# A change to a kernel

A Trainium2 kernel in Tile for eight cores. Each change is traced through the code before it is run; then its result is given, and at the end why.

## The inputs

From the reference program:

~~~python
kernel_name = 'mk_hybrid_d1_jaxref_r8_a47c65'
~~~

The reference program's inputs, by name, type and shape, before any split over the cores:

~~~text
L0_attn_a_hidden_states: bfloat16 [2, 512, 256]
L0_attn_a_w_qkv: bfloat16 [768, 256]
L0_attn_a_b_qkv: bfloat16 [768]
L0_attn_a_w_out: bfloat16 [256, 256]
L0_attn_a_b_out: bfloat16 [256]
L0_attn_b_q_kernel: bfloat16 [16, 256, 128]
L0_attn_b_kv_kernel: bfloat16 [2, 8, 256, 128]
L0_attn_b_out_kernel: bfloat16 [16, 128, 256]
L0_attn_b_q_norm_scale: bfloat16 [128]
L0_attn_b_k_norm_scale: bfloat16 [128]
L0_ffn_wg_router: bfloat16 [32, 256]
L0_ffn_w_gate: bfloat16 [32, 256, 176]
L0_ffn_w_up: bfloat16 [32, 256, 176]
L0_ffn_w_down: bfloat16 [32, 176, 256]
L0_ffn_ws_gate: bfloat16 [256, 352]
L0_ffn_ws_up: bfloat16 [256, 352]
L0_ffn_ws_down: bfloat16 [352, 256]
~~~

## The kernel

This version passes the check below. Parts that the changes do not touch are left out, as marked.

~~~python
import ml_dtypes
import numpy as np
import concourse.bass as bass
import concourse.tile as tile
from concourse import mybir
from concourse.libnrt import PhysicalAddress, get_dma_mask_from_physical, logical_to_physical_core_id
F32 = mybir.dt.float32
BF = mybir.dt.bfloat16
ACT = mybir.ActivationFunctionType
ALU = mybir.AluOpType
AX = mybir.AxisListType
GROUPS = [list(range(8))]
NEG = -1.0e30
# ... lines 14 to 17 left out
def _tables():
    frac = np.arange(0, 128, 2, dtype=np.float32) / 128
    ts = (10000.0 ** frac).astype(np.float32)
    ang = np.arange(0, 512, dtype=np.float32)[:, None] / ts[None, :]
    cos, sin = np.cos(ang), np.sin(ang)
    c = np.concatenate([cos, cos], 1).astype(np.float32)
    s = np.concatenate([-sin, sin], 1).astype(np.float32)
    t = np.arange(128)[:, None]
    u = np.arange(128)[None, :]
    own = np.where(u <= t, 0.0, NEG)
    halo = np.where(u > t, 0.0, NEG)
    first = np.full((128, 128), NEG)
    mask = np.stack([np.concatenate([halo if k else first, own], 1) for k in range(4)]).astype(np.float32)
    return c, s, mask
def kernel(tc: tile.TileContext, ins: dict, outs: list) -> None:
    nc = tc.nc
    out = outs[0]
    b16 = ml_dtypes.bfloat16
    x_in = ins["L0_attn_a_hidden_states"]
    cs, sn, mask_np = _tables()
    cst_d = nc.inline_tensor(np.concatenate([np.eye(128), np.triu(np.ones((128, 128)), 1)], 1).astype(b16), name="cst_iu")
    cT_d = nc.inline_tensor(np.ascontiguousarray(np.stack([cs.T, sn.T], 1)), name="cst_T")
    mask_d = nc.inline_tensor(mask_np.astype(b16), name="cst_mask")
    lt_np = (np.arange(8)[None, :] < np.arange(8)[:, None]).astype(b16)
    lt_d = nc.inline_tensor(np.ascontiguousarray(lt_np), name="cst_lt")
    with (
        tc.sbuf_pool(name="w", bufs=1) as W,
        tc.sbuf_pool(name="s", bufs=1) as S,
        tc.sbuf_pool(name="r", bufs=2) as R,
        tc.psum_pool(name="ps", bufs=7) as PS,
        tc.psum_pool(name="py", bufs=1) as PY,
    ):
        def ps32():
            return PS.tile([128, 512], F32, name="pb", tag="pb")
        def ps16():
            return PS.tile([128, 1024], BF, name="pb16", tag="pb")
        def table(name):
            nc.scalar.preload_act_table_set(name)
        EXPLN = "natural_log_exp_and_others"
        xb = W.tile([128, 4, 256], BF, name="xb")
        nc.sync.dma_start(out=xb[:], in_=x_in[0].rearrange("(k p) h -> p k h", p=128))
        cst = W.tile([128, 256], BF, name="cst")
        nc.scalar.dma_start(out=cst[:], in_=cst_d[:, :])
        ident, upper = cst[:, 0:128], cst[:, 128:256]
        wqkv = W.tile([128, 6, 256], BF, name="wqkv")
        qkv_r = ins["L0_attn_a_w_qkv"].rearrange("(k p) h -> p k h", p=128)
        nc.sync.dma_start(out=wqkv[:, 0:4, :], in_=qkv_r[:, 0:4, :])
        v8 = W.tile([8, 128], BF, name="v8")
        nc.scalar.dma_start(out=v8[0:6, :], in_=ins["L0_attn_a_b_qkv"].rearrange("(k p) -> k p", p=128))
        pid = nc.sync.partition_id()
        chunk = pid % 4
        xo = W.tile([128, 256], BF, name="xo")
        nc.sync.dma_start(out=xo[:], in_=x_in[0, bass.ds(chunk * 128, 128), :])
        nc.sync.dma_start(out=wqkv[:, 4:6, :], in_=qkv_r[:, 4:6, :])
        wo_a = W.tile([128, 2, 256], BF, name="wo_a")
        nc.sync.dma_start(out=wo_a[:], in_=ins["L0_attn_a_w_out"].rearrange("(k p) h -> p k h", p=128))
        bo_a = W.tile([1, 256], BF, name="bo_a")
        nc.scalar.dma_start(out=bo_a[:], in_=ins["L0_attn_a_b_out"].rearrange("(o h) -> o h", o=1))
        table(EXPLN)
        qn, kn = ins["L0_attn_b_q_norm_scale"], ins["L0_attn_b_k_norm_scale"]
        n4 = W.tile([4, 128], BF, name="n4")
        for i, v in enumerate((qn, kn)):
            v1 = v.rearrange("(o h) -> o h", o=1)
            nc.gpsimd.dma_start(out=n4[2 * i:2 * i + 1, :], in_=v1)
            nc.gpsimd.dma_start(out=n4[2 * i + 1:2 * i + 2, 0:64], in_=v1[:, 64:128])
            nc.gpsimd.dma_start(out=n4[2 * i + 1:2 * i + 2, 64:128], in_=v1[:, 0:64])
        wgr = W.tile([32, 256], BF, name="wgr")
        nc.sync.dma_start(out=wgr[:], in_=ins["L0_ffn_wg_router"][:, :])
        wsg = W.tile([128, 2, 352], BF, name="wsg")
        nc.sync.dma_start(out=wsg[:], in_=ins["L0_ffn_ws_gate"].rearrange("(p c) f -> p c f", c=2))
        wsu = W.tile([128, 2, 352], BF, name="wsu")
        nc.sync.dma_start(out=wsu[:], in_=ins["L0_ffn_ws_up"].rearrange("(p c) f -> p c f", c=2))
        wsd = W.tile([128, 3, 256], BF, name="wsd")
        nc.sync.dma_start(out=wsd[:, 0:2, :], in_=ins["L0_ffn_ws_down"][0:256, :].rearrange("(k p) d -> p k d", p=128))
        nc.sync.dma_start(out=wsd[0:96, 2, :], in_=ins["L0_ffn_ws_down"][256:352, :])
        ltr = W.tile([1, 8], BF, name="ltr")
        nc.sync.dma_start(out=ltr[:], in_=lt_d[bass.ds(pid, 1), :])
        eps5 = W.tile([128, 1], F32, name="eps5")
        nc.vector.memset(eps5[:], 1e-5)
        eps6 = W.tile([128, 1], F32, name="eps6")
        nc.vector.memset(eps6[:], 1e-6)
        lna = W.tile([128, 1], F32, name="lna")
# ... lines 100 to 105 stand in the diff
            wg.append(W.tile([128, 2, 8, 176], BF, name=f"wg{g}"))
            wu.append(W.tile([128, 2, 8, 176], BF, name=f"wu{g}"))
            wd.append(W.tile([128, 11, 256], BF, name=f"wd{g}"))
        wqk = W.tile([128, 24, 2, 128], BF, name="wqk")
        wqks = W.tile([128, 24, 2, 128], BF, name="wqks")
        wv = W.tile([128, 8, 2, 128], BF, name="wv")
        wob = W.tile([128, 16, 256], BF, name="wob")
# ... lines 113 to 131 stand in the diff
            nc.vector.bn_aggr(mv, st[:])
        def rstd(o, var_ap, eps, scale=1.0, bias=None):
            l = R.tile(list(o.shape), F32, name="lnv", tag=f"lnv{o.shape[-1]}")
            nc.scalar.activation(l[:], var_ap, ACT.Ln, bias=eps[:], scale=scale)
            if bias is None:
                nc.scalar.activation(o, l[:], ACT.Exp, scale=-0.5)
            else:
                nc.scalar.activation(o, l[:], ACT.Exp, scale=-0.5, bias=bias[:])
        def layernorm_stats(xap):
            mv = R.tile([128, 2], F32, name="mv", tag="mv")
            stats(mv[:], xap)
            rs = R.tile([128, 1], F32, name="rs", tag="rs")
            rstd(rs[:], mv[:, 1:2], eps5)
            return mv, rs
# ... lines 146 to 260 stand in the diff
            xT = F.tile([128, 4, 128], BF, name=f"xTf{tag}")
            p = ps16()
            for c in range(2):
                nc.tensor.transpose(p[:, c * 128:c * 128 + 128], xh[:, 0, c::2], ident)
            nc.vector.tensor_copy(xT[:, 0:2], p[:, 0:256].rearrange("p (k t) -> p k t", k=2))
# ... lines 266 to 275 stand in the diff
                    nc.tensor.matmul(lg[:, 0:32], xT[:, 2 * v + c, :], wgT[:, c, :], start=v + c == 0, stop=v + c == 2)
            lgs = F.tile([128, 32], F32, name=f"lgs{tag}")
            nc.vector.tensor_copy(lgs[:], lg[:, 0:32])
            m8 = F.tile([128, 8], F32, name=f"m8{tag}")
            nc.vector.max(m8[:], lgs[:])
            nm = F.tile([128, 1], F32, name=f"nmr{tag}")
            nc.vector.tensor_scalar_mul(nm[:], m8[:, 0:1], -1.0)
            sel = F.tile([128, 32], BF, name=f"sel{tag}")
            nc.vector.tensor_scalar(sel[:], lgs[:], m8[:, 5:6], None, ALU.is_ge)
            er = F.tile([128, 32], F32, name=f"er{tag}")
# ... lines 286 to 291 stand in the diff
            nc.vector.tensor_copy(cnt[:], p[0:1, 0:32])
            call = F.tile([1, 8, 32], BF, name=f"call{tag}")
            with tc.collective(replica_groups=GROUPS, shared_outs=[call[:]], sems=1) as cc:
                inc = cc.remote_dma_broadcast_einops(call[:], cnt[:], remote_sem=cc.sems[0], repeat="R p f -> S p R f")
                cc.wait_inc(cc.sems[0], inc, acquire=[call[:]])
            ew = F.tile([128, 32], F32, name=f"ew{tag}")
            es = F.tile([128, 1], F32, name=f"es{tag}")
            nc.vector.scalar_tensor_tensor(ew[:], lgs[:], m8[:, 5:6], er[:], ALU.is_ge, ALU.mult, accum_out=es[:])
# ... lines 300 to 367 stand in the diff
            p = ps16()
            for c in range(2):
                nc.tensor.transpose(p[:, c * 128:c * 128 + 128], xl[:, c::2], ident)
            xT = B.tile([128, 2, 128], BF, name="xTb")
            nc.vector.tensor_copy(xT[:], p[:, 0:256].rearrange("p (c t) -> p c t", c=2))
            kvo = B.tile([128, 2, 1024], BF, name="kvo")
            kvh = B.tile([128, 2, 1024], BF, name="kvh")
            qT = B.tile([128, 16, 128], BF, name="qT")
            rq = B.tile([128, 16], F32, name="rq")
            pss = PS.tile([128, 512], F32, name="pss", tag="pb")
            def proj(n4_):
                pa, pr = ps32(), ps32()
                for pt, w in ((pa, wqk), (pr, wqks)):
                    for i in range(4):
                        for c in range(2):
                            nc.tensor.matmul(pt[:, i * 128:i * 128 + 128], w[:, 4 * n4_ + i, c, :], xT[:, c, :], start=c == 0, stop=c == 1)
                sq = Q.tile([128, 512], BF, name="sq", tag="sq")
                nc.scalar.activation(sq[:], pa[:], ACT.Square)
                return pa, pr, sq
            def rope(pa, pr, tab, add_eng, o):
                ta = Q.tile([128, 4, 128], BF, name="ta", tag="ta")
                tb = Q.tile([128, 4, 128], BF, name="tb", tag="tb")
# ... lines 390 to 417 stand in the diff
                    rank = arm.logical % 8
                    dst = rank - rank % 4 + (rank + 1) % 4
                    peer = logical_to_physical_core_id(arm.logical - rank + dst, arm.node_id_4, trn_type="TRN2")
                    pa_ = PhysicalAddress.from_phys(peer)
                    cc.remote_dma(kvh[:], kvo[:], remote_sem=cc.sems[0], pid=pa_.pnc, routing_id=pa_.rid, dma_engine_mask=get_dma_mask_from_physical(arm.pa.phys, peer))
# ... lines 423 to 430 stand in the diff
            nmx = B.tile([128, 16], F32, name="nmx")
# ... lines 432 to 444 stand in the diff
                a, z = 2 * g, 2 * g + 2
                nc.vector.scalar_tensor_tensor(nmx[:, a:z], mxs[:, a:z], -1.0, rq[:, a:z], ALU.mult, ALU.mult)
                for i in range(2):
                    n = 2 * g + i
                    nc.scalar.activation(pb[:, i, :], sm_[:, i, :], ACT.Exp, bias=nmx[:, n:n + 1], scale=rq[:, n:n + 1], accum_out=sms[:, n:n + 1])
                P[g] = pb
            def norm(g):
                a, z = 2 * g, 2 * g + 2
                nc.vector.reciprocal(rcp[:, a:z], sms[:, a:z])
                nc.gpsimd.tensor_tensor(P[g][:], P[g][:], rcp[:, a:z].rearrange("p (i o) -> p i o", o=1).broadcast_to([128, 2, 256]), ALU.mult)
            def flip(g):
                pt = ps16()
                for i in range(2):
# ... lines 458 to 464 stand in the diff
                for t, vv in ((0, kvh), (1, kvo)):
                    nc.tensor.matmul(pe[:, 0:256], vv[:, 1, g * 128:g * 128 + 128], P[g][:, t * 256:t * 256 + 256], start=t == 0, stop=t == 1)
                nc.vector.tensor_copy(encT[:, 2 * g:2 * g + 2, :], pe[:, 0:256].rearrange("p (i t) -> p i t", i=2))
# ... lines 468 to 515 stand in the diff
~~~

## The check

Each version is built for the chip and then run in the instruction-level simulator with its race detector on. The run must end, and the outputs must be finite and agree with the reference within bounds. A version can fail by a data race, a semaphore race, a deadlock, NaN or inf, wrong values, a read of memory that it has not written, or a refusal by the build. The simulator fills memory that was never written with NaN and refuses most reads of bytes that still belong to an earlier tile. Tile gives a tile its slot at its first write; tiles of one tag take their slots in the order in which the code first writes them, while other ready work may be reordered; a deadlock over slots is found when the kernel is built.

## Change 1, to the kernel above

~~~diff
--- before.py
+++ after.py
@@ -100,6 +100,8 @@
         nc.vector.memset(lna[:], float(np.log(ASCALE)))
         ones = W.tile([128, 128], BF, name="ones")
         nc.vector.memset(ones[:], 1.0)
+        wones = W.tile([128, 512], BF, name="wones")
+        nc.vector.memset(wones[:], 1.0)
         wg, wu, wd = [], [], []
         wd_flat = ins["L0_ffn_w_down"].rearrange("e f d -> (e f) d")
         for g in range(4):
@@ -113,19 +115,29 @@
         cT = W.tile([128, 2, 128], F32, name="cT")
         mask = W.tile([128, 256], BF, name="mask")
         def load_ffn(G):
+            staged = []
             for g in range(4):
-                for w, key, eng in ((wg[g], "L0_ffn_w_gate", nc.gpsimd), (wu[g], "L0_ffn_w_up", nc.vector)):
+                for w, key in ((wg[g], "L0_ffn_w_gate"), (wu[g], "L0_ffn_w_up")):
                     st = G.tile([128, 8, 2, 176], BF, name="stg", tag="stg")
                     nc.sync.dma_start(out=st[:], in_=ins[key][8 * g:8 * g + 8].rearrange("e (p c) f -> p e c f", c=2))
-                    eng.tensor_copy(w[:], st[:].rearrange("p e c f -> p c e f"))
+                    if w is wg[g] and g:
+                        nc.gpsimd.tensor_copy(w[:], st[:].rearrange("p e c f -> p c e f"))
+                    else:
+                        nc.vector.tensor_copy(w[:], st[:].rearrange("p e c f -> p c e f"))
+                    yield
                 nc.sync.dma_start(out=wd[g][:], in_=wd_flat[1408 * g:1408 * (g + 1), :].rearrange("(p j) d -> p j d", j=11))
             kv = ins["L0_attn_b_kv_kernel"]
             nc.sync.dma_start(out=wqk[:, 16:24], in_=kv[0].rearrange("n (p c) h -> p n c h", c=2))
-            nc.sync.dma_start(out=wv[:], in_=kv[1].rearrange("n (p c) h -> p n c h", c=2))
-            nc.sync.dma_start(out=wqk[:, 0:16], in_=ins["L0_attn_b_q_kernel"].rearrange("n (p c) h -> p n c h", c=2))
             nc.sync.dma_start(out=cT[:], in_=cT_d[:, :, bass.ds(chunk * 128, 128)])
             nc.sync.dma_start(out=mask[:], in_=mask_d[bass.ds(chunk, 1), :, :].rearrange("o p f -> (o p) f"))
+            nc.sync.dma_start(out=wqk[:, 0:16], in_=ins["L0_attn_b_q_kernel"].rearrange("n (p c) h -> p n c h", c=2))
+            nc.sync.dma_start(out=wv[:], in_=kv[1].rearrange("n (p c) h -> p n c h", c=2))
             nc.sync.dma_start(out=wob[:], in_=ins["L0_attn_b_out_kernel"].rearrange("n h d -> h n d"))
+            yield
+        def warm(n, cols=512):
+            p = ps32()
+            for _ in range(n):
+                nc.tensor.matmul(p[:, 0:cols], ones[:], wones[:, 0:cols], start=True, stop=True)
         def stats(mv, xap):
             st = R.tile([128, 6], F32, name="bst", tag="bst")
             nc.vector.bn_stats(st[:], xap)
@@ -146,115 +158,115 @@
         def attention_a(A):
             xln = A.tile([128, 5, 256], BF, name="xln")
             mvo = A.tile([128, 2], F32, name="mvo")
+            mvb = A.tile([128, 4, 2], F32, name="mvb")
+            rso = A.tile([128, 1], F32, name="rso")
+            rsb = A.tile([128, 4], F32, name="rsb")
+            warm(8)
+            Mt = A.tile([128, 2, 256], BF, name="Mt")
+            pm = ps32()
+            for hc in range(2):
+                for oc in range(2):
+                    nc.tensor.matmul(pm[:, hc * 256:hc * 256 + 256], wqkv[:, oc, hc * 128:hc * 128 + 128], wqkv[:, 2 + oc, :], start=oc == 0, stop=oc == 1)
+            p8 = ps16()
+            nc.tensor.transpose(p8[:, 0:6], v8[0:6, :], ident[0:6, 0:6])
+            bqkv = A.tile([128, 6], BF, name="bqkv")
+            nc.scalar.copy(bqkv[:], p8[:, 0:6])
             stats(mvo[:], xo[:])
-            mvb = A.tile([128, 4, 2], F32, name="mvb")
-            for k in range(4):
-                stats(mvb[:, k, :], xb[:, k, :])
-            rso = A.tile([128, 1], F32, name="rso")
             rstd(rso[:], mvo[:, 1:2], eps5)
+            nc.scalar.copy(Mt[:], pm[:].rearrange("p (k h) -> p k h", k=2))
+            stats(mvb[:, 0, :], xb[:, 0, :])
+            stats(mvb[:, 1, :], xb[:, 1, :])
             nc.vector.tensor_scalar(xln[:, 4, :], xo[:], mvo[:, 0:1], rso[:], ALU.subtract, ALU.mult)
-            rsb = A.tile([128, 4], F32, name="rsb")
+            stats(mvb[:, 2, :], xb[:, 2, :])
+            stats(mvb[:, 3, :], xb[:, 3, :])
             rstd(rsb[:], mvb[:, :, 1], eps5)
-            for k in range(4):
-                eng = nc.gpsimd if k == 3 else nc.vector
-                eng.tensor_scalar(xln[:, k, :], xb[:, k, :], mvb[:, k, 0:1], rsb[:, k:k + 1], ALU.subtract, ALU.mult)
+            pb8 = ps32()
+            for hc in range(2):
+                for oc in range(2):
+                    nc.tensor.matmul(pb8[:, hc:hc + 1], wqkv[:, 2 + oc, hc * 128:hc * 128 + 128], bqkv[:, oc:oc + 1], start=oc == 0, stop=oc == 1)
+            bqk = A.tile([128, 2], F32, name="bqk")
+            nc.scalar.copy(bqk[:], pb8[:, 0:2])
+            woT = A.tile([128, 2, 256], BF, name="woT")
+            pw = ps16()
+            for oc in range(2):
+                for k in range(2):
+                    nc.tensor.transpose(pw[:, oc * 256 + k * 128:oc * 256 + k * 128 + 128], wo_a[:, k, oc * 128:oc * 128 + 128], ident)
+            nc.scalar.copy(woT[:], pw[:, 0:512].rearrange("p (k h) -> p k h", k=2))
+            warm(1)
             p = ps16()
             for hc in range(2):
                 nc.tensor.transpose(p[:, hc * 128:hc * 128 + 128], xln[:, 4, hc * 128:hc * 128 + 128], ident)
             xoT = A.tile([128, 2, 128], BF, name="xoT")
             nc.vector.tensor_copy(xoT[:], p[:, 0:256].rearrange("p (k t) -> p k t", k=2))
-            p8 = ps16()
-            nc.tensor.transpose(p8[:, 0:6], v8[0:6, :], ident[0:6, 0:6])
-            bqkv = A.tile([128, 6], BF, name="bqkv")
-            nc.scalar.copy(bqkv[:], p8[:, 0:6])
-            Mt = A.tile([128, 2, 256], BF, name="Mt")
-            p = ps32()
+            for k in range(4):
+                nc.vector.tensor_scalar(xln[:, k, :], xb[:, k, :], mvb[:, k, 0:1], rsb[:, k:k + 1], ALU.subtract, ALU.mult)
+            pq = ps32()
+            for h2 in range(2):
+                for hc in range(2):
+                    nc.tensor.matmul(pq[:, h2 * 128:h2 * 128 + 128], Mt[:, hc, h2 * 128:h2 * 128 + 128], xoT[:, hc, :], start=hc == 0, stop=hc == 1)
+            qm = A.tile([128, 2, 128], BF, name="qm")
+            for h2 in range(2):
+                nc.scalar.activation(qm[:, h2, :], pq[:, h2 * 128:h2 * 128 + 128], ACT.Identity, bias=bqk[:, h2:h2 + 1])
+            Nt = A.tile([128, 2, 256], BF, name="Nt")
+            pn = ps32()
             for hc in range(2):
                 for oc in range(2):
-                    nc.tensor.matmul(p[:, hc * 256:hc * 256 + 256], wqkv[:, oc, hc * 128:hc * 128 + 128], wqkv[:, 2 + oc, :], start=oc == 0, stop=oc == 1)
-            nc.scalar.copy(Mt[:], p[:].rearrange("p (k h) -> p k h", k=2))
-            p = ps32()
-            for hc in range(2):
-                for oc in range(2):
-                    nc.tensor.matmul(p[:, hc:hc + 1], wqkv[:, 2 + oc, hc * 128:hc * 128 + 128], bqkv[:, oc:oc + 1], start=oc == 0, stop=oc == 1)
-            bqk = A.tile([128, 2], F32, name="bqk")
-            nc.scalar.copy(bqk[:], p[:, 0:2])
-            p = ps32()
-            for h2 in range(2):
+                    nc.tensor.matmul(pn[:, hc * 256:hc * 256 + 256], wqkv[:, 4 + oc, hc * 128:hc * 128 + 128], woT[:, oc, :], start=oc == 0, stop=oc == 1)
+            xT = A.tile([128, 2, 4, 128], BF, name="xTa")
+            pt = [ps16(), ps16()]
+            for k in range(4):
                 for hc in range(2):
-                    nc.tensor.matmul(p[:, h2 * 128:h2 * 128 + 128], Mt[:, hc, h2 * 128:h2 * 128 + 128], xoT[:, hc, :], start=hc == 0, stop=hc == 1)
-            qm = A.tile([128, 2, 128], BF, name="qm")
-            for h2 in range(2):
-                if h2:
-                    nc.vector.tensor_scalar(qm[:, h2, :], p[:, h2 * 128:h2 * 128 + 128], bqk[:, h2:h2 + 1], None, ALU.add)
-                else:
-                    nc.scalar.activation(qm[:, h2, :], p[:, h2 * 128:h2 * 128 + 128], ACT.Identity, bias=bqk[:, h2:h2 + 1])
-            xT = A.tile([128, 2, 4, 128], BF, name="xTa")
-            for hc in range(2):
-                p = ps16()
-                for k in range(4):
-                    nc.tensor.transpose(p[:, k * 128:k * 128 + 128], xln[:, k, hc * 128:hc * 128 + 128], ident)
-                if hc:
-                    nc.vector.tensor_copy(xT[:, hc], p[:, 0:512].rearrange("p (k t) -> p k t", k=4))
-                else:
-                    nc.scalar.copy(xT[:, hc], p[:, 0:512].rearrange("p (k t) -> p k t", k=4))
+                    nc.tensor.transpose(pt[hc][:, k * 128:k * 128 + 128], xln[:, k, hc * 128:hc * 128 + 128], ident)
+            nc.scalar.copy(xT[:, 0], pt[0][:, 0:512].rearrange("p (k t) -> p k t", k=4))
+            nc.vector.tensor_copy(xT[:, 1], pt[1][:, 0:512].rearrange("p (k t) -> p k t", k=4))
             sc = ps32()
             for hc in range(2):
                 nc.tensor.matmul(sc[:], qm[:, hc, :], xT[:, hc].rearrange("p k t -> p (k t)"), start=hc == 0, stop=hc == 1)
+            nc.scalar.copy(Nt[:], pn[:].rearrange("p (k h) -> p k h", k=2))
             mx = A.tile([128, 1], F32, name="mx")
             nc.vector.reduce_max(mx[:], sc[:], axis=AX.X)
             nm = A.tile([128, 1], F32, name="nm")
             nc.vector.tensor_scalar_mul(nm[:], mx[:], -1.0 / 16)
+            vn = A.tile([128, 4, 256], BF, name="vn")
+            pv = [ps32(), ps32()]
+            for k in range(4):
+                for hc in range(2):
+                    nc.tensor.matmul(pv[k // 2][:, (k % 2) * 256:(k % 2) * 256 + 256], xT[:, hc, k, :], Nt[:, hc, :], start=hc == 0, stop=hc == 1)
+            pc = ps32()
+            for oc in range(2):
+                nc.tensor.matmul(pc[:, 0:256], bqkv[:, 4 + oc:5 + oc].broadcast_to([128, 128]), woT[:, oc, :], start=oc == 0, stop=False)
+            nc.tensor.matmul(pc[:, 0:256], ones[0:1, :], bo_a[:], start=False, stop=True)
             pa = A.tile([128, 512], BF, name="pa")
             sm = A.tile([128, 1], F32, name="sm")
             nc.scalar.activation(pa[:], sc[:], ACT.Exp, bias=nm[:], scale=1.0 / 16, accum_out=sm[:])
-            woT = A.tile([128, 2, 256], BF, name="woT")
+            nc.scalar.copy(vn[:, 2:4, :], pv[1][:].rearrange("p (k h) -> p k h", k=2))
+            nc.vector.tensor_copy(vn[:, 0:2, :], pv[0][:].rearrange("p (k h) -> p k h", k=2))
+            x0 = A.tile([128, 256], F32, name="x0")
+            nc.vector.tensor_tensor(x0[:], xo[:], pc[:, 0:256], ALU.add)
             p = ps16()
-            for oc in range(2):
-                for k in range(2):
-                    nc.tensor.transpose(p[:, oc * 256 + k * 128:oc * 256 + k * 128 + 128], wo_a[:, k, oc * 128:oc * 128 + 128], ident)
-            nc.scalar.copy(woT[:], p[:, 0:512].rearrange("p (k h) -> p k h", k=2))
-            Nt = A.tile([128, 2, 256], BF, name="Nt")
-            p = ps32()
-            for hc in range(2):
-                for oc in range(2):
-                    nc.tensor.matmul(p[:, hc * 256:hc * 256 + 256], wqkv[:, 4 + oc, hc * 128:hc * 128 + 128], woT[:, oc, :], start=oc == 0, stop=oc == 1)
-            nc.scalar.copy(Nt[:], p[:].rearrange("p (k h) -> p k h", k=2))
-            p = ps32()
-            for oc in range(2):
-                nc.tensor.matmul(p[:, 0:256], bqkv[:, 4 + oc:5 + oc].broadcast_to([128, 128]), woT[:, oc, :], start=oc == 0, stop=False)
-            nc.tensor.matmul(p[:, 0:256], ones[0:1, :], bo_a[:], start=False, stop=True)
-            x0 = A.tile([128, 256], F32, name="x0")
-            nc.vector.tensor_tensor(x0[:], xo[:], p[:, 0:256], ALU.add)
-            vn = A.tile([128, 4, 256], BF, name="vn")
-            for k2 in range(2):
-                p = ps32()
-                for i in range(2):
-                    for hc in range(2):
-                        nc.tensor.matmul(p[:, i * 256:i * 256 + 256], xT[:, hc, 2 * k2 + i, :], Nt[:, hc, :], start=hc == 0, stop=hc == 1)
-                nc.scalar.copy(vn[:, 2 * k2:2 * k2 + 2, :], p[:].rearrange("p (k h) -> p k h", k=2))
+            for c in range(2):
+                nc.tensor.transpose(p[:, c * 32:c * 32 + 32], wgr[:, c::2], ident[0:32, 0:32])
+            nc.tensor.transpose(p[:, 64:68], n4[:, :], ident[0:4, 0:4])
+            warm(2)
+            wgT = S.tile([128, 2, 32], BF, name="wgT")
+            nc.vector.tensor_copy(wgT[:], p[:, 0:64].rearrange("p (c e) -> p c e", c=2))
+            nsc = S.tile([128, 4], F32, name="nsc")
+            nc.vector.tensor_copy(nsc[:], p[:, 64:68])
             rc = A.tile([128, 1], F32, name="rc")
-            nc.vector.reciprocal(rc[:], sm[:])
             p = ps16()
             for k in range(4):
                 nc.tensor.transpose(p[:, k * 128:k * 128 + 128], pa[:, k * 128:k * 128 + 128], ident)
             paT = A.tile([128, 4, 128], BF, name="paT")
             nc.vector.tensor_copy(paT[:], p[:, 0:512].rearrange("p (k t) -> p k t", k=4))
+            nc.vector.reciprocal(rc[:], sm[:])
             p = ps32()
             for k in range(4):
                 nc.tensor.matmul(p[:, 0:256], paT[:, k, :], vn[:, k, :], start=k == 0, stop=k == 3)
             x1 = S.tile([128, 256], F32, name="x1")
             nc.vector.scalar_tensor_tensor(x1[:], p[:, 0:256], rc[:], x0[:], ALU.mult, ALU.add)
-            p = ps16()
-            for c in range(2):
-                nc.tensor.transpose(p[:, c * 32:c * 32 + 32], wgr[:, c::2], ident[0:32, 0:32])
-            nc.tensor.transpose(p[:, 64:68], n4[:, :], ident[0:4, 0:4])
-            wgT = S.tile([128, 2, 32], BF, name="wgT")
-            nc.vector.tensor_copy(wgT[:], p[:, 0:64].rearrange("p (c e) -> p c e", c=2))
-            nsc = S.tile([128, 4], F32, name="nsc")
-            nc.vector.tensor_copy(nsc[:], p[:, 64:68])
             return x1, wgT, nsc
-        def ffn(F, x, wgT, tag, last):
+        def ffn(F, x, wgT, tag, last, stage):
+            warm(4)
             mv, rs = layernorm_stats(x[:])
             xh = F.tile([128, 2, 256], BF, name=f"xh{tag}")
             nc.vector.tensor_scalar(xh[:, 0, :], x[:], mv[:, 0:1], rs[:], ALU.subtract, ALU.mult)
@@ -266,10 +278,43 @@
             xn = F.tile([128, 256], F32, name=f"xn{tag}")
             nc.vector.tensor_scalar(xn[:], x[:], mv[:, 0:1], rs[:], ALU.subtract, ALU.mult)
             nc.vector.tensor_tensor(xh[:, 1, :], xn[:], xh[:, 0, :], ALU.subtract)
+            y = PY.tile([128, 256], F32, name="y", tag="y")
+            hs = F.tile([128, 3, 128], BF, name=f"hs{tag}")
+            hh = [F.tile([128, 11, 128], BF, name=f"h{g}_{tag}") for g in range(4)]
+            wb = F.tile([128, 4, 128], BF, name=f"wb{tag}")
+            def block_mm(g, b):
+                js = range(4 * b, min(4 * b + 4, 11))
+                pg, pu = ps32(), ps32()
+                for pt, w in ((pg, wg[g]), (pu, wu[g])):
+                    for i, j in enumerate(js):
+                        for c in range(2):
+                            nc.tensor.matmul(pt[:, i * 128:i * 128 + 128], w[:, c, :, :].rearrange("p e f -> p (e f)")[:, j::11], xT[:, c, :], start=c == 0, stop=c == 1)
+                return g, b, len(js), pg, pu
+            def block_act(g, b, m, pg, pu):
+                n = m * 128
+                sg = R.tile([128, 512], BF, name="sg", tag="sg")
+                nc.scalar.activation(sg[:, 0:n], pg[:, 0:n], ACT.Silu)
+                nc.vector.tensor_tensor(hh[g][:, 4 * b:4 * b + m, :], sg[:, 0:n].rearrange("p (k t) -> p k t", t=128), pu[:, 0:n].rearrange("p (k t) -> p k t", t=128), ALU.mult)
+            def weigh(g, a, z):
+                nc.vector.tensor_tensor(hh[g][:, a:z], hh[g][:, a:z], wb[:, g:g + 1, :].broadcast_to([128, z - a, 128]), ALU.mult)
+            def down(g, lo, hi, js=range(11), first=False, end=False):
+                for j in js:
+                    nc.tensor.matmul(y[:, lo:hi], hh[g][:, j, :], wd[g][:, j, lo:hi], start=first and j == 0, stop=end and j == 10)
+            def down_shared(lo, hi, end):
+                for k in range(3):
+                    n = 128 if k < 2 else 96
+                    nc.tensor.matmul(y[:, lo:hi], hs[0:n, k, :], wsd[0:n, k, lo:hi], start=False, stop=end and k == 2)
+            pg, pu = ps32(), ps32()
+            for k in range(3):
+                n = 128 if k < 2 else 96
+                for pt, w in ((pg, wsg), (pu, wsu)):
+                    for c in range(2):
+                        nc.tensor.matmul(pt[0:n, k * 128:k * 128 + 128], w[:, c, k * 128:k * 128 + n], xT[:, c, :], start=c == 0, stop=c == 1)
             p = ps16()
             for c in range(2):
                 nc.tensor.transpose(p[:, c * 128:c * 128 + 128], xh[:, 1, c::2], ident)
             nc.vector.tensor_copy(xT[:, 2:4], p[:, 0:256].rearrange("p (k t) -> p k t", k=2))
+            warm(1, 256)
             lg = ps32()
             for v in range(2):
                 for c in range(2):
@@ -286,6 +331,7 @@
             zs = F.tile([128, 1], F32, name=f"zs{tag}")
             nc.scalar.activation(er[:], lgs[:], ACT.Exp, bias=nm[:], accum_out=zs[:])
             table("silu_and_others")
+            b0 = block_mm(0, 0)
             p = ps32()
             nc.tensor.matmul(p[0:1, 0:32], ones[:, 0:1], sel[:], start=True, stop=True)
             cnt = F.tile([1, 32], BF, name=f"cnt{tag}")
@@ -300,68 +346,67 @@
             nc.vector.scalar_tensor_tensor(es[:], zs[:], 1e-20, es[:], ALU.mult, ALU.add)
             nc.vector.reciprocal(es[:], es[:])
             nc.vector.tensor_scalar(ew[:], ew[:], es[:], None, ALU.mult)
+            sg = R.tile([128, 512], BF, name="sg", tag="sg")
+            for (n, lo, hi) in ((128, 0, 2), (96, 2, 3)):
+                nc.scalar.activation(sg[0:n, lo * 128:hi * 128], pg[0:n, lo * 128:hi * 128], ACT.Silu)
+                nc.vector.tensor_tensor(hs[0:n, lo:hi, :].rearrange("p k t -> p (k t)"), sg[0:n, lo * 128:hi * 128], pu[0:n, lo * 128:hi * 128], ALU.mult)
+            b1 = block_mm(0, 1)
+            block_act(*b0)
+            b2 = block_mm(0, 2)
+            block_act(*b1)
+            next(stage, None)
+            next(stage, None)
+            b0 = block_mm(1, 0)
+            block_act(*b2)
             pp = ps32()
             nc.tensor.matmul(pp[:, 0:32], upper, sel[:], start=True, stop=False)
             for r in range(8):
                 nc.tensor.matmul(pp[:, 0:32], ltr[0:1, r:r + 1].broadcast_to([1, 128]), call[:, r, :], start=False, stop=r == 7)
             ww = F.tile([128, 32, 16], BF, name=f"ww{tag}")
             nc.vector.scalar_tensor_tensor(ww[:], pp[:, 0:32].rearrange("p (e o) -> p e o", o=1).broadcast_to([128, 32, 16]), float(CAP), ew[:].rearrange("p (e o) -> p e o", o=1).broadcast_to([128, 32, 16]), ALU.is_lt, ALU.mult)
-            wb = F.tile([128, 4, 128], BF, name=f"wb{tag}")
-            p = ps32()
+            b1 = block_mm(1, 1)
+            block_act(*b0)
+            pw = ps32()
             for g in range(4):
-                nc.tensor.matmul(p[:, g * 128:g * 128 + 128], ww[:, 8 * g:8 * g + 8, :].rearrange("p e o -> p (e o)"), ident, start=True, stop=True)
-            nc.vector.tensor_copy(wb[:], p[:].rearrange("p (g t) -> p g t", g=4))
-            y = PY.tile([128, 256], F32, name="y", tag="y")
-            hs = F.tile([128, 3, 128], BF, name=f"hs{tag}")
-            hh = [F.tile([128, 11, 128], BF, name=f"h{g}_{tag}") for g in range(4)]
-            def shared():
-                pg, pu = ps32(), ps32()
-                for k in range(3):
-                    n = 128 if k < 2 else 96
-                    for pt, w in ((pg, wsg), (pu, wsu)):
-                        for c in range(2):
-                            nc.tensor.matmul(pt[0:n, k * 128:k * 128 + 128], w[:, c, k * 128:k * 128 + n], xT[:, c, :], start=c == 0, stop=c == 1)
-                sg = R.tile([128, 512], BF, name="sg", tag="sg")
-                for (n, lo, hi) in ((128, 0, 2), (96, 2, 3)):
-                    nc.scalar.activation(sg[0:n, lo * 128:hi * 128], pg[0:n, lo * 128:hi * 128], ACT.Silu)
-                    nc.vector.tensor_tensor(hs[0:n, lo:hi, :].rearrange("p k t -> p (k t)"), sg[0:n, lo * 128:hi * 128], pu[0:n, lo * 128:hi * 128], ALU.mult)
-            def gateup(g):
-                for j0 in (0, 4, 8):
-                    js = range(j0, min(j0 + 4, 11))
-                    n = len(js) * 128
-                    pg, pu = ps32(), ps32()
-                    for pt, w in ((pg, wg[g]), (pu, wu[g])):
-                        for j in js:
-                            for c in range(2):
-                                nc.tensor.matmul(pt[:, (j - j0) * 128:(j - j0) * 128 + 128], w[:, c, :, :].rearrange("p e f -> p (e f)")[:, j::11], xT[:, c, :], start=c == 0, stop=c == 1)
-                    sg = R.tile([128, 512], BF, name="sg", tag="sg")
-                    nc.scalar.activation(sg[:, 0:n], pg[:, 0:n], ACT.Silu)
-                    nc.vector.tensor_tensor(hh[g][:, j0:j0 + len(js), :], sg[:, 0:n].rearrange("p (k t) -> p k t", t=128), pu[:, 0:n].rearrange("p (k t) -> p k t", t=128), ALU.mult)
-            def weigh(g):
-                nc.vector.tensor_tensor(hh[g][:], hh[g][:], wb[:, g:g + 1, :].broadcast_to([128, 11, 128]), ALU.mult)
-            def down(g, lo, hi, first=False, end=False):
-                for j in range(11):
-                    nc.tensor.matmul(y[:, lo:hi], hh[g][:, j, :], wd[g][:, j, lo:hi], start=first and j == 0, stop=end and j == 10)
-            def down_shared(lo, hi, end):
-                for k in range(3):
-                    n = 128 if k < 2 else 96
-                    nc.tensor.matmul(y[:, lo:hi], hs[0:n, k, :], wsd[0:n, k, lo:hi], start=False, stop=end and k == 2)
+                nc.tensor.matmul(pw[:, g * 128:g * 128 + 128], ww[:, 8 * g:8 * g + 8, :].rearrange("p e o -> p (e o)"), ident, start=True, stop=True)
+            nc.vector.tensor_copy(wb[:], pw[:].rearrange("p (g t) -> p g t", g=4))
+            weigh(0, 0, 11)
+            b2 = block_mm(1, 2)
+            block_act(*b1)
+            next(stage, None)
+            next(stage, None)
             hi = 128 if last else 256
-            shared()
-            for g in range(4):
-                gateup(g)
-                if g:
-                    down(g - 1, 0, hi, first=g == 1)
-                if g == 1:
+            down(0, 0, hi, first=True)
+            block_act(*b2)
+            weigh(1, 0, 11)
+            for g in (2, 3):
+                b0 = block_mm(g, 0)
+                if g == 2:
                     down_shared(0, hi, False)
-                weigh(g)
-            down(3, 0, hi, end=True)
+                b1 = block_mm(g, 1)
+                block_act(*b0)
+                down(g - 1, 0, hi, js=range(0, 6))
+                block_act(*b1)
+                b2 = block_mm(g, 2)
+                if g == 2:
+                    next(stage, None)
+                    next(stage, None)
+                weigh(g, 0, 8)
+                down(g - 1, 0, hi, js=range(6, 11))
+                block_act(*b2)
+                weigh(g, 8, 11)
             if last:
-                for g in range(4):
-                    down(g, 128, 256, first=g == 0)
+                down(0, 128, 256, first=True)
+                down(3, 0, hi, end=True)
+                down(1, 128, 256)
+                down(2, 128, 256)
+                down(3, 128, 256)
                 down_shared(128, 256, True)
+            else:
+                down(3, 0, hi, end=True)
             return y
         def attention_b(B, Q, x, nsc):
+            warm(6)
             mv, rs = layernorm_stats(x[:])
             xl = B.tile([128, 256], BF, name="xlb")
             nc.vector.tensor_scalar(xl[:], x[:], mv[:, 0:1], rs[:], ALU.subtract, ALU.mult)
@@ -390,28 +435,35 @@
                 nc.vector.tensor_tensor(ta[:], pa[:].rearrange("p (i t) -> p i t", i=4), tab[:, 0:1, :].broadcast_to([128, 4, 128]), ALU.mult)
                 nc.vector.tensor_tensor(tb[:], pr[:].rearrange("p (i t) -> p i t", i=4), tab[:, 1:2, :].broadcast_to([128, 4, 128]), ALU.mult)
                 add_eng.tensor_tensor(o, ta[:], tb[:], ALU.add)
-            def kproj(hf):
-                pa, pr, sq = proj(4 + hf)
-                p = ps32()
-                nc.tensor.matmul(p[:], ones[:], sq[:], start=True, stop=True)
-                rk = Q.tile([128, 512], F32, name="rk", tag="rk")
-                rstd(rk[:], p[:], eps6, 1.0 / 128)
-                kr = Q.tile([128, 4, 128], BF, name="kr", tag="kr")
-                rope(pa, pr, ck, nc.vector, kr[:])
-                nc.vector.tensor_tensor(kvo[:, 0, 512 * hf:512 * hf + 512], kr[:].rearrange("p i t -> p (i t)"), rk[:], ALU.mult)
-            def qproj(q4):
-                pa, pr, sq = proj(q4)
+            def qrope(q4, pa, pr, sq):
                 for i in range(4):
                     nc.tensor.matmul(pss[:, 4 * q4 + i:4 * q4 + i + 1], sq[:, i * 128:i * 128 + 128], ones[:, 0:1], start=True, stop=True)
                 rope(pa, pr, cq, nc.gpsimd, qT[:, 4 * q4:4 * q4 + 4, :])
-                rstd(rq[:, 4 * q4:4 * q4 + 4], pss[:, 4 * q4:4 * q4 + 4], eps6, 1.0 / 128, bias=lna)
-            kproj(0)
-            kproj(1)
-            for hf in range(2):
-                p = ps32()
-                for c in range(2):
-                    nc.tensor.matmul(p[:].rearrange("p (n h) -> p n h", h=128), xT[:, c, :], wv[:, 4 * hf:4 * hf + 4, c, :], start=c == 0, stop=c == 1)
-                nc.scalar.copy(kvo[:, 1, 512 * hf:512 * hf + 512], p[:])
+            def krms(p):
+                rk = Q.tile([128, 512], F32, name="rk", tag="rk")
+                rstd(rk[:], p[:], eps6, 1.0 / 128)
+                return rk
+            kr = [Q.tile([128, 4, 128], BF, name=f"kr{i}", tag=f"kr{i}") for i in range(2)]
+            k0 = proj(4)
+            k1 = proj(5)
+            rope(*k0[:2], ck, nc.vector, kr[0][:])
+            p0 = ps32()
+            nc.tensor.matmul(p0[:], ones[:], k0[2][:], start=True, stop=True)
+            rk0 = krms(p0)
+            rope(*k1[:2], ck, nc.vector, kr[1][:])
+            pv0 = ps32()
+            for c in range(2):
+                nc.tensor.matmul(pv0[:].rearrange("p (n h) -> p n h", h=128), xT[:, c, :], wv[:, 0:4, c, :], start=c == 0, stop=c == 1)
+            p1 = ps32()
+            nc.tensor.matmul(p1[:], ones[:], k1[2][:], start=True, stop=True)
+            rk1 = krms(p1)
+            pv1 = ps32()
+            for c in range(2):
+                nc.tensor.matmul(pv1[:].rearrange("p (n h) -> p n h", h=128), xT[:, c, :], wv[:, 4:8, c, :], start=c == 0, stop=c == 1)
+            nc.scalar.copy(kvo[:, 1, 0:512], pv0[:])
+            nc.scalar.copy(kvo[:, 1, 512:1024], pv1[:])
+            for hf, rk in ((0, rk0), (1, rk1)):
+                nc.vector.tensor_tensor(kvo[:, 0, 512 * hf:512 * hf + 512], kr[hf][:].rearrange("p i t -> p (i t)"), rk[:], ALU.mult)
             tick = B.tile([1, 8, 32], BF, name="tick")
             with tc.collective(replica_groups=GROUPS, shared_outs=[kvh[:], tick[:]], sems=2) as cc:
                 for arm in tc.SwitchCoreId([mybir.EngineType.Pool], n=256):
@@ -423,8 +475,11 @@
                 inc = cc.remote_dma_broadcast_einops(tick[:], cst[0:1, 0:32], remote_sem=cc.sems[1], repeat="R p f -> S p R f")
                 cc.wait_inc(cc.sems[0], 16, acquire=[kvh[:]])
                 cc.wait_inc(cc.sems[1], inc, acquire=[tick[:]])
-            for q4 in range(4):
-                qproj(q4)
+            q0 = proj(0)
+            q1 = proj(1)
+            qrope(0, *q0)
+            qrope(1, *q1)
+            rstd(rq[:, 0:8], pss[:, 0:8], eps6, 1.0 / 128, bias=lna)
             yb = PY.tile([128, 256], F32, name="yb", tag="y")
             encT = B.tile([128, 16, 128], BF, name="encT")
             mxs = B.tile([128, 16], F32, name="mxs")
@@ -432,13 +487,16 @@
             sms = B.tile([128, 16], F32, name="sms")
             rcp = B.tile([128, 16], F32, name="rcp")
             P = {}
-            def score(g):
+            def score_mm(g):
                 sp = ps32()
-                sm_ = Q.tile([128, 2, 256], F32, name="smk", tag="smk")
-                pb = Q.tile([128, 2, 256], BF, name="pbx", tag="pbx")
                 for i in range(2):
                     for t, kk in ((1, kvo), (0, kvh)):
                         nc.tensor.matmul(sp[:, i * 256 + t * 128:i * 256 + t * 128 + 128], qT[:, 2 * g + i, :], kk[:, 0, g * 128:g * 128 + 128], start=True, stop=True)
+                P[g] = sp
+            def softmax(g):
+                sp = P[g]
+                sm_ = Q.tile([128, 2, 256], F32, name="smk", tag="smk")
+                pb = Q.tile([128, 2, 256], BF, name="pbx", tag="pbx")
                 for i in range(2):
                     n = 2 * g + i
                     nc.vector.tensor_tensor_reduce(sm_[:, i, :], sp[:, i * 256:i * 256 + 256], mask[:], 1.0, NEG, ALU.add, ALU.max, mxs[:, n:n + 1])
@@ -458,7 +516,10 @@
                     for t in range(2):
                         nc.tensor.transpose(pt[:, (2 * t + i) * 128:(2 * t + i) * 128 + 128], P[g][:, i, t * 128:t * 128 + 128], ident)
                 pT = Q.tile([128, 512], BF, name="pT", tag="pT")
-                nc.scalar.copy(pT[:], pt[:, 0:512])
+                if g % 2:
+                    nc.vector.tensor_copy(pT[:], pt[:, 0:512])
+                else:
+                    nc.scalar.copy(pT[:], pt[:, 0:512])
                 P[g] = pT
             def value(g):
                 pe = ps32()
@@ -468,48 +529,59 @@
             def project(g):
                 for n in (2 * g, 2 * g + 1):
                     nc.tensor.matmul(yb[:], encT[:, n, :], wob[:, n, :], start=n == 0, stop=n == 15)
-            E = mybir.EngineType
-            with tc.manual_schedule(engines={E.PE, E.Activation, E.DVE}):
-                for s in range(12):
-                    if s < 8:
-                        score(s)
-                    if 1 <= s < 9:
-                        norm(s - 1)
-                    if 2 <= s < 10:
-                        flip(s - 2)
-                    if 3 <= s < 11:
-                        value(s - 3)
-                    if 4 <= s:
-                        project(s - 4)
+            for s in range(13):
+                if s < 8:
+                    score_mm(s)
+                if 1 <= s < 9:
+                    softmax(s - 1)
+                if s in (1, 2):
+                    qx = proj(s + 1)
+                    qrope(s + 1, *qx)
+                    if s == 2:
+                        rstd(rq[:, 8:16], pss[:, 8:16], eps6, 1.0 / 128, bias=lna)
+                if 2 <= s < 10:
+                    norm(s - 2)
+                if 3 <= s < 11:
+                    flip(s - 3)
+                if 4 <= s < 12:
+                    value(s - 4)
+                if 5 <= s:
+                    project(s - 5)
             return yb
-        with tc.sbuf_pool(name="a", bufs=1) as A, tc.sbuf_pool(name="g", bufs=2) as G:
-            load_ffn(G)
-            x1, wgT, nsc = attention_a(A)
-            for n0, n1 in ((16, 24), (0, 16)):
-                nc.gpsimd.tensor_copy(wqks[:, n0:n1, :, 0:64], wqk[:, n0:n1, :, 64:128])
-                nc.gpsimd.tensor_copy(wqks[:, n0:n1, :, 64:128], wqk[:, n0:n1, :, 0:64])
-            cq = W.tile([128, 2, 128], F32, name="cq")
-            ck = W.tile([128, 2, 128], F32, name="ck")
-            for i in range(2):
-                nc.gpsimd.tensor_scalar(cq[:, i, :], cT[:, i, :], nsc[:, i:i + 1], None, ALU.mult)
-                nc.gpsimd.tensor_scalar(ck[:, i, :], cT[:, i, :], nsc[:, 2 + i:3 + i], None, ALU.mult)
-            with tc.sbuf_pool(name="fa", bufs=1) as F:
-                y = ffn(F, x1, wgT, "A", False)
-                x2 = S.tile([128, 256], F32, name="x2")
-                nc.vector.tensor_tensor(x2[:], x1[:], y[:], ALU.add)
-            table(EXPLN)
-        with tc.sbuf_pool(name="b", bufs=1) as B, tc.sbuf_pool(name="q", bufs=3) as Q:
-            yb = attention_b(B, Q, x2, nsc)
-            x3 = S.tile([128, 256], F32, name="x3")
-            nc.vector.tensor_tensor(x3[:], x2[:], yb[:], ALU.add)
-        with tc.sbuf_pool(name="fb", bufs=1) as F:
-            y = ffn(F, x3, wgT, "B", True)
-            for h in range(2):
-                lo = 128 * h
-                x4 = F.tile([128, 128], BF, name=f"x4{h}")
-                nc.vector.tensor_tensor(x4[:], x3[:, lo:lo + 128], y[:, lo:lo + 128], ALU.add)
-                oall = F.tile([128, 8, 128], BF, name=f"oall{h}")
-                with tc.collective(replica_groups=GROUPS, shared_outs=[oall[:]], sems=1) as cc:
-                    inc = cc.remote_dma_broadcast_einops(oall[:], x4[:], remote_sem=cc.sems[0], repeat="R p f -> S p R f")
-                    cc.wait_inc(cc.sems[0], inc, acquire=[oall[:]])
-                nc.sync.dma_start(out=out.rearrange("b (k p) h -> p (b k) h", p=128)[:, :, lo:lo + 128], in_=oall[:])
+        E = mybir.EngineType
+        with tc.manual_schedule(engines={E.PE, E.Activation, E.DVE}):
+            with tc.sbuf_pool(name="a", bufs=1) as A, tc.sbuf_pool(name="g", bufs=2) as G:
+                stage = load_ffn(G)
+                next(stage)
+                next(stage)
+                x1, wgT, nsc = attention_a(A)
+                for n0, n1 in ((16, 24), (0, 16)):
+                    nc.gpsimd.tensor_copy(wqks[:, n0:n1, :, 0:64], wqk[:, n0:n1, :, 64:128])
+                    nc.gpsimd.tensor_copy(wqks[:, n0:n1, :, 64:128], wqk[:, n0:n1, :, 0:64])
+                cq = W.tile([128, 2, 128], F32, name="cq")
+                ck = W.tile([128, 2, 128], F32, name="ck")
+                for i in range(2):
+                    nc.gpsimd.tensor_scalar(cq[:, i, :], cT[:, i, :], nsc[:, i:i + 1], None, ALU.mult)
+                    nc.gpsimd.tensor_scalar(ck[:, i, :], cT[:, i, :], nsc[:, 2 + i:3 + i], None, ALU.mult)
+                with tc.sbuf_pool(name="fa", bufs=1) as F:
+                    y = ffn(F, x1, wgT, "A", False, stage)
+                    for _ in stage:
+                        pass
+                    x2 = S.tile([128, 256], F32, name="x2")
+                    nc.vector.tensor_tensor(x2[:], x1[:], y[:], ALU.add)
+                table(EXPLN)
+            with tc.sbuf_pool(name="b", bufs=1) as B, tc.sbuf_pool(name="q", bufs=3) as Q:
+                yb = attention_b(B, Q, x2, nsc)
+                x3 = S.tile([128, 256], F32, name="x3")
+                nc.vector.tensor_tensor(x3[:], x2[:], yb[:], ALU.add)
+            with tc.sbuf_pool(name="fb", bufs=1) as F:
+                y = ffn(F, x3, wgT, "B", True, iter(()))
+                for h in range(2):
+                    lo = 128 * h
+                    x4 = F.tile([128, 128], BF, name=f"x4{h}")
+                    nc.vector.tensor_tensor(x4[:], x3[:, lo:lo + 128], y[:, lo:lo + 128], ALU.add)
+                    oall = F.tile([128, 8, 128], BF, name=f"oall{h}")
+                    with tc.collective(replica_groups=GROUPS, shared_outs=[oall[:]], sems=1) as cc:
+                        inc = cc.remote_dma_broadcast_einops(oall[:], x4[:], remote_sem=cc.sems[0], repeat="R p f -> S p R f")
+                        cc.wait_inc(cc.sems[0], inc, acquire=[oall[:]])
+                    nc.sync.dma_start(out=out.rearrange("b (k p) h -> p (b k) h", p=128)[:, :, lo:lo + 128], in_=oall[:])
~~~

### Trace

1. The hunks in order.
   - Setup: adds `wones` [128, 512] BF in pool W, with a vector memset.
   - `load_ffn`: becomes a generator with a `yield` after each gate or up copy. It moves the wg0 and wu copies to the vector engine, reorders the `wqk`/`cT`/`mask`/`wv`/`wob` loads and adds a last `yield`. New `warm` writes "pb" tiles.
   - `attention_a`: reordered, with pm, p8, pb8, pw, pq, pn, pt, pv and pc on tag "pb".
   - `ffn`: takes `stage`; split into `block_mm`, `block_act`, `weigh` ranges and `down` ranges on the one bank of `y`; calls `next(stage, None)` six times; reorders the `last` tail.
   - `attention_b`: K and V split, Q projections interleaved, `score` split in two, pipeline of 13 steps.
   - Driver: `manual_schedule` over the whole body. Two `next(stage)` calls come before `attention_a`, and the rest drain after `ffn` A.

2. `wones`: memset over all 512 columns before any `warm`. `warm` multiplies `ones` by `wones[:, 0:cols]` into at most 512 fp32 columns, which is one bank. `ones` is also set first. Operands and bytes are in order, and nothing reads the result.

3. Are seven "pb" slots enough under a fixed order?
   - `attention_a`: around the scores, pn, pt[0], pt[1] and sc make 4. `Nt` and the `xT` copies free three of them before pv[0], pv[1] and pc, giving 4 again.
   - `ffn`: the shared pg and pu (2), b0 (2) and the count tile make 5. The shared Silu and multiply stand before `b1 = block_mm(0, 1)`.
   - `attention_b`: k0 (2), k1 (2), p0, pv0 and p1 make 7 if nothing is freed. pv1 needs one slot, and `rope(*k0[:2], ...)` with its Square stands earlier and needs only k0.
   - Loop at s=2: pss, sp1, sp2, pa, pr and pt make 6, with softmax(1) already ahead of `proj`.
   No slot cycle appears.

4. Does `pbx` with 3 buffers hold? At step s, softmax(s-1) opens a tile while s-2 and s-3 are live. Tile s-4 had its flip at step s-1, so three fit. For the `rq` columns, softmax(3) at s=4 reads columns 6 and 7 from the first `rstd`, and softmax(4) at s=5 reads 8 and 9, written at s=2. For `qT`, score_mm(4) at s=4 reads heads 8 and 9, roped at s=1. These indices close.

5. The generator, counted by hand. Each of four trips of `g` yields twice, after wg[g] and after wu[g]; then `nc.sync.dma_start(out=wd[g][:], ...)` runs on the following resume. The `kv` lines stand at the depth of `for g`, so they run only after all four trips.
   - next 1 and 2: wg[0], wu[0], in the driver.
   - next 3 and 4, in `ffn` A: wd[0], wg[1], then wu[1].
   - next 5 and 6: wd[1], wg[2], then wu[2].
   - next 7 and 8, inside `g == 2`: wd[2], wg[3], then wu[3].
   - next 9, in `for _ in stage`: wd[3], `wqk`, `cT`, `mask`, `wv`, `wob`.

6. Are the gate and up weights written before use? `block_mm(0, 0)` follows next 2, `block_mm(1, 0)` follows next 4, g=2 follows next 6 and g=3 follows next 8. wd[0], wd[1] and wd[2] are issued at nexts 3, 5 and 7, ahead of `down(0)`, `down(1)` (first at g=2) and `down(2)` (g=3). The middle trips are sound.

7. What of wd[3]? `ffn` A ends with `down(3, 0, hi, end=True)`, whose matmuls read `wd[3][:, j, lo:hi]`. The only write of wd[3] is at next 9, after `ffn` returns. Eight resumes leave the generator stopped at the yield after wu[3], one line short of that DMA. The read therefore precedes its write in code order, so the write can only be ordered after it.

8. What of `wqk` and `cT`? After `attention_a` and before `ffn` A the driver runs `nc.gpsimd.tensor_copy(wqks[:, n0:n1, :, 0:64], wqk[:, n0:n1, :, 64:128])` and `nc.gpsimd.tensor_scalar(cq[:, i, :], cT[:, i, :], ...)`. Only two resumes have happened by then, so no DMA into `wqk` or `cT` has been issued. In the passing version `load_ffn(G)` ran whole before `attention_a`. Here the old loads' precedence went with the generator. Pool is not among the manual-schedule engines, but dependencies follow code order: a read, then a write, gives only write-after-read. No other printed line writes `wqk` or `cT`. These tiles are read with no data, and indeed with no slot from a first write.

9. The accumulation in `y`. `y` is [128, 256] fp32, 1 KiB in one bank. In the `last` branch `down(0, 128, 256, first=True)` comes before `down(3, 0, hi, end=True)` with hi=128. The Trainium skill's PSUM page states that a first matmul clears the written-bits of the whole 2 KiB bank in the quadrants it writes, data aside. Columns 0:128 then hold groups 0, 1, 2 and the shared part with clear bits, and the first matmul of `down(3, 0, 128)` overwrites them. On a chip that half would be finite but wrong in the second `ffn`. In `ffn` A only one first matmul opens the bank, so its order is fine.

10. Remaining places. `kvo` halves are all written before the collective: the V copies and both K multiplies stand ahead of it. `mask`, `wv` and `wob` are read in `attention_b`, after next 9, and are covered.

11. Weighing. Step 9 is a certain fault, but only late, in the last `ffn`. Steps 7 and 8 are certain on every schedule and come earlier: the `wqk` and `cT` reads precede every write of those tiles, with wd[3] behind them. The forecast is a failure by reading never-written memory. A different refusal by the build for a tile without a slot is the lesser alternative, and step 9's fault would be met only after that.

Verdict before the run: it reads memory that it has not written, or goes out of bounds (chance of passing: 2 in 100).

### Result

The version read memory that it had not written, or went out of bounds.

~~~text
concourse.bass_interp.WorkerFailure: Worker process crashed during simulation: 1 (exit code 1), 2 (exit code 1), 3 (exit code 1), 4 (exit code 1), 5 (exit code 1), 6 (exit code 1), 7 (exit code 1), 8 (exit code 1)
Worker 1 raised RuntimeError: Attempt to read data for sbuf tensor wqk_167 (id: 36) accessed memory that's uninitialized
(The other workers' errors are in this exception's `raised`, and on stderr.)
~~~

## Trying a fix

Steps 5 and 8 found it: worker 1's uninitialized `wqk_167` (id 36) is `wqk`, read by the `wqks` copies after two resumes, while its DMA awaits next 9. The loads must precede the first `yield`. Step 7's `wd[3]` and step 9's order in `y` are mended too.

~~~diff
--- before.py
+++ after.py
@@ -116,6 +116,13 @@
         mask = W.tile([128, 256], BF, name="mask")
         def load_ffn(G):
-            staged = []
+            kv = ins["L0_attn_b_kv_kernel"]
+            nc.sync.dma_start(out=wqk[:, 16:24], in_=kv[0].rearrange("n (p c) h -> p n c h", c=2))
+            nc.sync.dma_start(out=cT[:], in_=cT_d[:, :, bass.ds(chunk * 128, 128)])
+            nc.sync.dma_start(out=mask[:], in_=mask_d[bass.ds(chunk, 1), :, :].rearrange("o p f -> (o p) f"))
+            nc.sync.dma_start(out=wqk[:, 0:16], in_=ins["L0_attn_b_q_kernel"].rearrange("n (p c) h -> p n c h", c=2))
+            nc.sync.dma_start(out=wv[:], in_=kv[1].rearrange("n (p c) h -> p n c h", c=2))
+            nc.sync.dma_start(out=wob[:], in_=ins["L0_attn_b_out_kernel"].rearrange("n h d -> h n d"))
             for g in range(4):
+                nc.sync.dma_start(out=wd[g][:], in_=wd_flat[1408 * g:1408 * (g + 1), :].rearrange("(p j) d -> p j d", j=11))
                 for w, key in ((wg[g], "L0_ffn_w_gate"), (wu[g], "L0_ffn_w_up")):
                     st = G.tile([128, 8, 2, 176], BF, name="stg", tag="stg")
@@ -126,13 +133,4 @@
                         nc.vector.tensor_copy(w[:], st[:].rearrange("p e c f -> p c e f"))
                     yield
-                nc.sync.dma_start(out=wd[g][:], in_=wd_flat[1408 * g:1408 * (g + 1), :].rearrange("(p j) d -> p j d", j=11))
-            kv = ins["L0_attn_b_kv_kernel"]
-            nc.sync.dma_start(out=wqk[:, 16:24], in_=kv[0].rearrange("n (p c) h -> p n c h", c=2))
-            nc.sync.dma_start(out=cT[:], in_=cT_d[:, :, bass.ds(chunk * 128, 128)])
-            nc.sync.dma_start(out=mask[:], in_=mask_d[bass.ds(chunk, 1), :, :].rearrange("o p f -> (o p) f"))
-            nc.sync.dma_start(out=wqk[:, 0:16], in_=ins["L0_attn_b_q_kernel"].rearrange("n (p c) h -> p n c h", c=2))
-            nc.sync.dma_start(out=wv[:], in_=kv[1].rearrange("n (p c) h -> p n c h", c=2))
-            nc.sync.dma_start(out=wob[:], in_=ins["L0_attn_b_out_kernel"].rearrange("n h d -> h n d"))
-            yield
         def warm(n, cols=512):
             p = ps32()
@@ -397,6 +395,6 @@
                 weigh(g, 8, 11)
             if last:
+                down(3, 0, hi, end=True)
                 down(0, 128, 256, first=True)
-                down(3, 0, hi, end=True)
                 down(1, 128, 256)
                 down(2, 128, 256)
~~~

Eight yields remain for the two driver and six `ffn` resumes. The first resume writes `wqk`, `cT` and `wd[0]`; the seventh writes `wd[3]`, ahead of `down(3, ...)`. Columns 0:128 of `y` are complete before the second first matmul clears the bank's bits. No tile or buffer is added, so space is unchanged. The remaining risk is the manual schedule over the whole body, where seven PSUM slots or a fixed queue order could still block; the recounted slots suggest otherwise. Chance of passing: 80 in 100.

The patched version passed the check.

The pass confirms that every load now precedes its first reader; the patched version was not run on a chip. The patch cures the fault. The try is stricter than the code needs where it says that the loads must precede the first `yield`: the driver resumes twice before the copies, so for `wqk` and `cT` a place before the second `yield` would also stand ahead of their readers. The patch gives up the projection loads' place behind the expert weights and, in the `last` tail, the start of `down(0, 128, 256, first=True)` ahead of `down(3, 0, hi, end=True)`. No run tested the `wd[3]` move or that swap alone, so neither is proven.

## Why change 1 failed

Code order decides which write a read waits for: a DMA traced after a read can only be ordered behind it. This comes from the language's dependency tracking as the code uses it. In the passing kernel `load_ffn(G)` ran whole before `attention_a`, so the copies and the `cT` multiplies had their loads in front of them.

A chip would be harmed: by the code, `wqks` would be built from bytes that no DMA had yet filled (not run).

The trace in hindsight. Step 8 decided it, and the message naming `wqk` confirms it; step 5's resume count holds. Step 7's `wd[3]` read is a second fault by the code, not run; the patched version issues that DMA at the seventh resume. Step 9's cleared bits in `y` are a third, not run; the patched version restores the order in which columns 0:128 are finished first. Step 11's forecast is right; the build refusal that it named as a lesser alternative did not occur. Step 1 is false where it says that the `wu` copies move to the vector engine: they were there already, and only the `wg[0]` copy moves. Step 3 is false where it counts `pt` at s=2: `flip(0)` first runs at s=3, so the count there is 5, still within seven. Step 8's remark that the tiles are read with no slot is not borne out for `wqk`: the build accepted the kernel, and the simulator read the SBUF tensor `wqk_167` and found it uninitialized.

To carry over. When a loader becomes a generator, count the resumes made before each consumer and check that every DMA the consumer reads stands before the matching yield, the code after the last loop trip included.
